# A change to a kernel

A Trainium2 kernel in raw Bass. Each change is traced through the code before it is run; then its result is given, and at the end why.

## The inputs

From the reference program:

~~~python
kernel_name = 'mk_xattn_ffn_d4_seqx_r8_c213b9'
~~~

The reference program's inputs, by name, type and shape:

~~~text
x: float32 [32, 64, 128]
ctx_1024: float32 [32, 64, 128]
_lenS2: int32 [32]
mask_BxS2_bk0: bool [32, 64]
L0_xattn_igate_w: float32 [4, 384]
L0_xattn_igate_b: float32 [4]
L0_xattn_fgate_w: float32 [4, 384]
L0_xattn_fgate_b: float32 [4]
L0_xattn_out_w: float32 [128]
L0_ffn_router_w: float32 [8, 128]
L0_ffn_w1: float32 [8, 256, 128]
L0_ffn_b1: float32 [8, 256]
L0_ffn_w2: float32 [8, 128, 256]
L0_ffn_b2: float32 [8, 128]
L1_xattn_Wq: float32 [128, 1024]
L1_xattn_Wk: float32 [128, 1024]
L1_xattn_Wv: float32 [128, 1024]
L1_xattn_Wo: float32 [1024, 128]
L1_xattn_q_norm_w: float32 [64]
L1_xattn_k_norm_w: float32 [64]
L1_ffn_gate_w: float32 [8, 128]
L1_ffn_up_w: float32 [8, 128, 128]
L1_ffn_up_b: float32 [8, 128]
L1_ffn_down_w: float32 [8, 128, 128]
L1_ffn_down_b: float32 [8, 128]
L1_ffn_sh_up_w: float32 [128, 128]
L1_ffn_sh_up_b: float32 [128]
L1_ffn_sh_down_w: float32 [128, 128]
L1_ffn_sh_down_b: float32 [128]
L2_xattn_sa_wq: float32 [128, 1024]
L2_xattn_sa_wk: float32 [128, 1024]
L2_xattn_sa_wv: float32 [128, 1024]
L2_xattn_sa_wo: float32 [1024, 128]
L2_xattn_sa_bo: float32 [128]
L2_xattn_ca_wq: float32 [128, 1024]
L2_xattn_ca_wk: float32 [128, 1024]
L2_xattn_ca_wv: float32 [128, 1024]
L2_xattn_ca_wo: float32 [1024, 128]
L2_xattn_ca_bo: float32 [128]
L2_xattn_ln1_g: float32 [128]
L2_xattn_ln1_b: float32 [128]
L2_xattn_ln2_g: float32 [128]
L2_xattn_ln2_b: float32 [128]
L2_xattn_ln3_g: float32 [128]
L2_xattn_ln3_b: float32 [128]
L2_xattn_fc1_w: float32 [128, 512]
L2_xattn_fc1_b: float32 [512]
L2_xattn_fc2_w: float32 [512, 128]
L2_xattn_fc2_b: float32 [128]
L2_ffn_ternary_weight: int32 [128, 128]
L2_ffn_bias: float32 [128]
L2_ffn_act_scale: float32 []
L3_xattn_Wq: float32 [128, 128]
L3_xattn_bq: float32 [128]
L3_xattn_Wk: float32 [128, 128]
L3_xattn_bk: float32 [128]
L3_xattn_Wv: float32 [128, 128]
L3_xattn_bv: float32 [128]
L3_xattn_Wo: float32 [128, 128]
L3_xattn_bo: float32 [128]
L3_ffn_W_in: float32 [128, 512]
L3_ffn_b_in: float32 [512]
L3_ffn_W_out: float32 [512, 128]
L3_ffn_b_out: float32 [128]
~~~

## The kernel

This version passes the check below. Parts that the changes do not touch are left out, as marked.

~~~python
from contextlib import ExitStack
import concourse.bass as bass
from concourse import mybir
F32 = mybir.dt.float32
I32 = mybir.dt.int32
U32 = mybir.dt.uint32
U8 = mybir.dt.uint8
ALU = mybir.AluOpType
ACT = mybir.ActivationFunctionType
AX = mybir.AxisListType.X
ABSMAX = bass.bass_isa.ReduceOp.absmax
P = 128
B, S, D = 32, 64, 128
T = B * S
TILES = T // P
PAIRS = TILES // 2
# ... lines 17 to 23 left out
SECTIONS = [
# ... lines 25 to 31 left out
    ("l3_wq", 128), ("l3_wk", 128), ("l3_wv", 128), ("l3_wo", 128), ("l3_qkvb", 3),
# ... lines 33 to 35 left out
ROWS = ["out_w", "sa_bo", "ca_bo", "ln1_g", "ln1_b", "ln2_g", "ln2_b", "ln3_g", "ln3_b", "fc2_b",
        "tern_b", "l3_bo", "l3_bout"]
class Stage:
    def __init__(self, index, units, before, sems, reps=PAIRS, ring=6, shift=0, banks=None):
# ... lines 40 to 73 left out
def build_program(nc, wpack, x_in, ctxT_in, rows_in, moeb_in, lens_in, mask_in, tern_in, scale_in, out,
                  layers=8):
    es = ExitStack()
    with es:
# ... lines 78 to 86 left out
        def w(name):
            a, n = wcol[name]
            return W[:, a:a + n]
        x_all = sb("x_all", [P, TILES, D])
        xT_all = sb("xT_all", [P, T])
        ctxT_all = sb("ctxT_all", [P, T])
        tok_all = sb("tok_all", [P, TILES, D])
        neg_len = sb("neg_len", [P, T])
        neg_mask = sb("neg_mask", [P, T])
        rows = sb("rows", [P, len(ROWS), D])
        moeb = sb("moeb", [9, 2, D])
        ternw = sb("ternw", [P, D])
# ... lines 99 to 101 left out
        xn = sb("xn", [P, 2, D])
        xr = sb("xr", [P, 2, D])
        st = sb("st", [P, 2, 6])
        mv = sb("mv", [P, 2, 2])
        var = sb("var", [P, 2])
        rstd = sb("rstd", [P, 2])
# ... lines 108 to 130 left out
        eps = sb("eps", [P, 1])
# ... lines 132 to 134 left out
        ybank = bank(6)[:, 0:PT].rearrange("p (u d) -> p u d", u=2)
# ... lines 136 to 138 left out
        tern_i = work[:, 11008:11008 + D].bitcast(I32)
        def row(name, n=2):
            i = ROWS.index(name)
            return rows[:, i:i + 1, :].to_broadcast([P, n, D])
        def pair(ap3, p):
            return ap3[:, bass.ds(2 * p, 2), :]
# ... lines 145 to 158 left out
        xn_ready = sem("xn_ready")
# ... lines 160 to 163 left out
        var_ready = sem("var_ready")
# ... lines 165 to 232 left out
        banks3 = {"s00": 2, "s01": 3, "s10": 0, "s11": 1, "o": 4, "qk": 5, "p00": 2, "p01": 3, "v": 4, "p10": 0,
                  "p11": 1, "o_last": 4}
        queries1, first2, second2 = [("qk", "a")], [("s00", "v"), ("s01", "v")], [("s10", "v"), ("s11", "v")]
        turned3 = [("p00", "a"), ("p01", "a"), ("v", "v"), ("p10", "a"), ("p11", "a")]
        att3.pro = stage(queries1 + first2, 1, banks=banks3)
        att3.one = stage(second2 + queries1 + turned3 + first2, 1, banks=banks3)
        att3.body = stage([("o", "v")] + second2 + queries1 + turned3 + first2, PAIRS - 2, banks=banks3)
        att3.epi = stage([("o", "v")] + second2 + turned3 + [("o_last", "v")], 1, banks=banks3)
        hid3 = stage([(f"up{c}", "a") for c in range(4)], PAIRS // 2)
        out3 = stage([])
        plan = {0: [], 1: [lstm], 2: [moe0], 3: [att1], 4: [moe1], 5: [satt, catt, ffn2], 6: [tern], 7: [att3],
                8: [hid3, out3]}
        run = [s for k in range(layers + 1) for s in plan[k]]
        weight_group = {lstm: 0, moe0: 1, att1: 2, moe1: 3}
        class Handoff:
            def __init__(self, name, n):
                self.sem, self.n = sem(name), n
            def at(self, p, k):
                return self.sem, p * self.n + k
        main = (st[:], mv[:], var[:], rstd[:])
        inner = (small[:, 0:12].rearrange("p (u n) -> p u n", u=2), small[:, 12:16].rearrange("p (u n) -> p u n", u=2),
# ... lines 254 to 260 stand in the diff
            v.drain()
# ... lines 262 to 274 stand in the diff
        for s in [first] + run:
            per = {ffn2: 2, lstm: 1}.get(s, 1)
            if s in (hid3, out3):
                per = 0
            roots[s] = (count, per)
            count += 4 if s is first else per * PAIRS
        def root(s, p, k):
            return p * roots[s][1] + (roots[s][0] + k)
        def take_root(g, s, p, k):
            take_root_of(g, root(s, p, k), main)
        def take_root_of(g, value, held):
            g.wait_ge(var_ready, value)
            _, _, var, rstd = held
            g.tensor_tensor(rstd, var, nhalf[:, 0:2], ALU.pow).then_inc(rstd_ready, 1)
        def store_normed(v, s, p):
            pass
        def turn_normed(pe, g, read=None):
            pe.wait_ge(xn_ready, g)
            pe.wait_ge(xt_stored, g)
            for u in range(2):
                ins = pe.transpose(xtbank[:, u * P:(u + 1) * P], xn[:, u, :], ident[:])
                if read and u == 0:
                    ins.then_inc(read, 1)
            ins.then_inc(xt_filled, 1)
# ... lines 299 to 304 left out
        def g_of(s, p):
            return p + PAIRS * stages_run.index(s)
# ... lines 307 to 339 left out
        normed = (xn, xr)
# ... lines 341 to 363 left out
        def first_vector(v):
            def stats(c):
                v.wait_ge(x_in_done[c // 2], 16)
                for t in range(4 * c, 4 * c + 4):
                    v.bn_stats(st16[:, t, :], x_all[:, t, :])
# ... lines 369 to 372 left out
                v.tensor_scalar(var16[:, 4 * c:4 * c + 4], mv16[:, 4 * c:4 * c + 4, 1], 1e-5, None, ALU.add) \
                    .then_inc(var_ready, 1)
            def apply(p):
# ... lines 376 to 378 left out
                for u in range(2):
                    t = 2 * p + u
                    ins = v.tensor_scalar(normed[p % 2][:, u, :], x_all[:, t, :], mv16[:, t, 0:1], rstd16[:, t:t + 1],
                                          ALU.subtract, ALU.mult)
                ins.then_inc(xn_ready, 1)
# ... lines 384 to 404 left out
            v.scalar_tensor_tensor(out=lstm_center.rearrange("p (h e) -> p h e", h=4),
                                   in0=quarter[:, :, None].to_broadcast([P, 4, 32]), scalar=-1.0 / 32,
# ... lines 407 to 409 left out
            v.tensor_scalar(lstm_ow.rearrange("p (u d) -> p u d", u=2), row("out_w"), 1.0, None, ALU.add) \
# ... lines 411 to 418 left out
            v.tensor_tensor(neg_len[:].rearrange("p (b k) -> p b k", k=S),
                            iseq[:, None, :].to_broadcast([P, B, S]),
                            lensf[:, :, None].to_broadcast([P, B, S]), ALU.is_ge)
# ... lines 422 to 431 left out
        def first_tensor(pe):
# ... lines 433 to 451 left out
            for p in range(PAIRS):
                pe.wait_ge(xn_ready, p + 1)
# ... lines 454 to 467 left out
        def lstm_tensor(pe):
# ... lines 469 to 526 left out
            for p in range(PAIRS):
# ... lines 528 to 534 left out
                if p >= 2:
                    turn_normed(pe, g_of(s, p) - 1)
        def lstm_tensor_late(pe):
            turn_normed(pe, g_of(lstm, PAIRS - 1))
        def lstm_scalar(act):
# ... lines 540 to 549 left out
            act.activation(lstm_z, rows_bank[:, PT:2 * PT], ACT.Identity, bias=w("gate_bias")[0:64, 1:2])
            act.activation(lstm_ig, rows_bank[:, 0:PT], ACT.Identity, bias=w("gate_bias")[0:64, 0:1]) \
# ... lines 552 to 556 left out
            act.activation(lstm_e, lstm_e, ACT.Ln, bias=1.0).then_inc(ln_made, 1)
# ... lines 558 to 576 left out
        def lstm_vector(v, opening):
# ... lines 578 to 604 left out
            def scale(p):
# ... lines 606 to 608 left out
                v.tensor_tensor(lstm_n[p % 2].rearrange("p (g e) -> p g e", e=32),
                                bank(s.bank(f"n{p}"))[:, 0:264].rearrange("p (g e) -> p g e", e=33)[:, :, 0:32],
                                lstm_hq[:, :, None].to_broadcast([P, 8, 32]), ALU.mult).then_inc(dve_emptied, 1)
                v.drain().then_inc(scaled.sem, 1)
            def residual(p):
                v.wait_ge(*weighted.at(p, 1))
                v.tensor_tensor(pair(x_all, p), lstm_w[p % 2], pair(x_all, p), ALU.add)
                v.drain()
                norm_stats(v, pair(x_all, p))
            def ending(p):
                v.wait_ge(xt_filled, g_of(s, p) + BUMP)
                norm_apply(v, pair(x_all, p), xn, root(s, p, 1)).then_inc(xn_ready, 1)
# ... lines 621 to 624 left out
            v.scalar_tensor_tensor(out=lstm_lf, in0=lstm_z, scalar=0.0, in1=lstm_e, op0=ALU.min, op1=ALU.subtract)
# ... lines 626 to 629 left out
            v.tensor_tensor(lstm_g, lstm_ig, lstm_cs, ALU.subtract).then_inc(g_made, 1)
# ... lines 631 to 633 left out
            for f in range(2):
                v.tensor_tensor(lstm_rhs[32:64, f, :, :, :],
                                lstm_G[32:64, P * f:P * f + P].rearrange("p (b q) -> p b q", b=2)[:, :, None, :]
                                .to_broadcast([32, 2, 4, S]),
                                neg_hsel[32:64, None, :, None].to_broadcast([32, 2, 4, S]), ALU.mult) \
# ... lines 639 to 658 left out
        def lstm_pool(g):
            s = lstm
            def queries(p):
# ... lines 662 to 664 left out
                g.tensor_tensor(lstm_q[p % 2], cols(xT_all, p)[:, None, :].to_broadcast([P, 2, PT]),
                                qmask[:, :, None].to_broadcast([P, 2, PT]), ALU.mult)
                g.drain().then_inc(staged, 1)
            def spread(p):
                g.wait_ge(g_made, 1)
                f, t = p // 4, 2 * (p % 4)
                g.tensor_tensor(lstm_lhs[0:32, 2 * p:2 * p + 2, :],
                                lstm_g[0:32, None, P * f:P * f + P].to_broadcast([32, 2, P]),
                                tsel[0:32, t:t + 2, None].to_broadcast([32, 2, P]), ALU.mult)
                g.drain().then_inc(lhs_made.sem, 1)
            def selectors(f, lo, hi):
                g.tensor_copy(lstm_lhs[64:128, 8 * f + lo:8 * f + hi, :].rearrange("p t (b k) -> p (t b) k", b=2),
                              ident[64:128, None, 64:128].to_broadcast([64, 2 * (hi - lo), S]))
                g.drain()
                g.tensor_copy(lstm_lhs[32:64, 8 * f + lo:8 * f + hi, :],
                              tsel[32:64, lo:hi, None].to_broadcast([32, hi - lo, P]))
                g.drain()
            g.wait_ge(selectors_made, 1)
            g.tensor_copy(lstm_rhs[64:128].rearrange("p f b h q -> p (f b h) q"),
                          causal[64:128, None, :].to_broadcast([64, 16, S]))
            g.drain()
            g.tensor_copy(lstm_rhs[0:32].rearrange("p f b h q -> p (f b) h q"),
                          hsel[0:32, None, :, None].to_broadcast([32, 4, 4, S]))
# ... lines 688 to 721 left out
        def moe(s):
# ... lines 723 to 726 left out
            dnw = w("m0_down").rearrange("p (c f) -> p c f", f=D)
            def tensor(pe):
# ... lines 729 to 735 left out
                def part(ring, i, p):
                    g = g_of(s, p)
                    pe.wait_ge(staged, g + 1 - PAIRS)
                    for name in ring.names:
# ... lines 740 to 758 left out
                        else:
# ... lines 760 to 762 left out
                            for u in range(2):
                                for e in range(2):
                                    for c in range(2):
                                        k = 2 * (2 * j + e) + c
                                        ins = pe.matmul(bk[:, (2 * u + e) * D:(2 * u + e + 1) * D],
# ... lines 768 to 774 left out
                        if name == "down2":
                            turn_normed(pe, g)
                        if name == "down3":
                            pe.wait_ge(*ring.emptied(i, "combT"))
                            for u in range(2):
                                ins = pe.matmul(ybank[:, u, :], combT[0:8, u * P:(u + 1) * P], moeb[0:8, 0, :],
# ... lines 781 to 788 left out
            def scalar(act):
                def part(ring, i, p):
                    for name in ring.names:
# ... lines 792 to 801 left out
                        for c in range(2):
                            ins = act.activation(hT[:, 2 * j + c, :], bank(ring.bank(name))[:, c * PT:(c + 1) * PT],
                                                 ACT.Gelu, bias=w("m0_upb")[:, 2 * j + c:2 * j + c + 1])
# ... lines 805 to 814 left out
            def sort(v, ring, i, p):
# ... lines 816 to 822 left out
                v.tensor_tensor(ds8, mx8, mx8[:, :, 0:1].to_broadcast([P, 2, 8]), ALU.subtract) \
# ... lines 824 to 828 left out
            def weigh(v, p):
# ... lines 830 to 834 left out
                v.tensor_tensor(wtop, es8[:, :, 0:2], tsum[:, :, None].to_broadcast([P, 2, 2]), ALU.mult)
# ... lines 836 to 843 left out
            def add_up(v, p):
                for u in range(2):
                    v.reduce_sum(xr[:, u, :], prod[:, u, :, :].rearrange("p e d -> p d e"), AX)
                v.drain()
                v.tensor_tensor(pair(x_all, p), xr[:], pair(x_all, p), ALU.add)
                v.drain()
                v.wait_ge(y_filled, p + yb(s))
                v.tensor_tensor(pair(x_all, p), ybank, pair(x_all, p), ALU.add)
                v.drain()
                norm_stats(v, pair(x_all, p))
            def ending(v, p):
                v.wait_ge(xt_filled, g_of(s, p) + BUMP)
                norm_apply(v, pair(x_all, p), xn, root(s, p, 1)).then_inc(xn_ready, 1)
            def vector(v):
                def combine(ring, i, p):
                    v.drain()
                    for name in ring.names[1:]:
# ... lines 861 to 870 left out
                        for u in range(2):
                            ins = v.tensor_tensor(prod[:, u, 2 * j:2 * j + 2, :], bk[:, u, :, :],
                                                  comb[:, u, 2 * j:2 * j + 2, None].to_broadcast([P, 2, D]), ALU.mult)
# ... lines 874 to 893 left out
        def moe_shared(s):
# ... lines 895 to 899 left out
            dnw = w("m1_down").rearrange("p (c f) -> p c f", f=D)
# ... lines 901 to 937 left out
            def tensor(pe, follow):
                def down(p, k, scaled):
# ... lines 940 to 943 left out
                    for u in range(2):
                        pe.matmul(ybank[:, u, :], combT4[k][0:9, u * P:(u + 1) * P], moeb[0:9, 1, :],
                                  start=True, stop=False)
                        for e in (8, 0, 1, 2, 3, 4, 5, 6, 7):
                            ins = pe.matmul(ybank[:, u, :], hidden[k][:, e, u * P:(u + 1) * P], dnw[:, e, :],
                                            start=False, stop=(e == 7))
                    ins.then_inc(y_filled, 1)
                def part(ring, i, p, k, loop=False):
# ... lines 952 to 984 left out
                    if loop or p > 1:
                        turn_normed(pe, g_of(s, p) - 1)
                    elif p == 0:
                        turn_normed(pe, g_of(s, 0))
                    if ring is s.epi:
# ... lines 990 to 992 left out
                        turn_normed(pe, g_of(s, p))
                steps1(pe, part)
            def scalar(act, follow):
                act.preload_act_table(ACT.Silu)
                def part(ring, i, p, k, loop=False):
                    act.wait_ge(banks_filled, ring.filled(i, "combT"))
                    act.activation(combT4[k], bank(ring.bank("combT"))[:, 0:PT], ACT.Copy).then_inc(act_emptied, 1)
                    for j in range(5):
                        act.wait_ge(banks_filled, ring.filled(i, f"up{j}"))
                        for c in range(2 * j, min(2 * j + 2, 9)):
                            ins = act.activation(hidden[k][:, c, :],
                                                 bank(ring.bank(f"up{j}"))[:, (c % 2) * PT:(c % 2 + 1) * PT],
                                                 ACT.Silu, bias=w("m1_upb")[:, c:c + 1])
# ... lines 1006 to 1014 left out
            def vector_steps(v):
                def sort(ring, i, p):
# ... lines 1017 to 1023 left out
                    v.tensor_tensor(ds8, mx8, mx8[:, :, 0:1].to_broadcast([P, 2, 8]), ALU.subtract) \
# ... lines 1025 to 1030 left out
                    v.tensor_tensor(chosen, iota8[:, None, 0:8].to_broadcast([P, 4, 8]),
                                    idx4[:, :, None].to_broadcast([P, 4, 8]), ALU.is_equal)
                def weigh(p):
# ... lines 1034 to 1041 left out
                    v.tensor_tensor(wtop, es8[:, :, 0:2], tsum[:, :, None].to_broadcast([P, 2, 2]), ALU.mult)
                    v.drain()
                    v.tensor_tensor(chosen, chosen, wtop4[:, :, None].to_broadcast([P, 4, 8]), ALU.mult)
                    v.drain()
                    v.tensor_tensor(comb4[:, :, :, 0:8], chosen2[:, :, 0, None, :].to_broadcast([P, 2, 4, 8]),
                                    chosen2[:, :, 1, None, :].to_broadcast([P, 2, 4, 8]), ALU.add) \
# ... lines 1048 to 1055 left out
                def sum_up(p):
                    v.wait_ge(y_filled, p + yb(s))
                    v.tensor_tensor(pair(x_all, p), ybank, pair(x_all, p), ALU.add).then_inc(y_taken.sem, 1)
                    v.drain()
                    norm_stats(v, pair(x_all, p))
                def ending(p):
                    v.wait_ge(xt_filled, g_of(s, p) + BUMP)
                    norm_apply(v, pair(x_all, p), xn, root(s, p, 1))
                    v.drain()
                    v.tensor_tensor(pair(tok_all, p), xn[:], row("sa_bo"), ALU.add).then_inc(xn_ready, 1)
# ... lines 1066 to 1077 left out
                def head():
# ... lines 1079 to 1083 left out
                    v.tensor_copy(sel, tsum[:, :, None].to_broadcast([P, 2, P]))
# ... lines 1085 to 1088 left out
                def main():
# ... lines 1090 to 1094 left out
                return head, main
# ... lines 1096 to 1115 left out
        def soft_in(v, s, i, p, u, neg, h):
            every = sm[:, u, :].rearrange("p (g k) -> p g k", k=S)
            if neg is not None:
                for half in range(2):
                    v.wait_ge(banks_filled, s.filled(i, f"s{u}{half}"))
                    v.tensor_tensor(sm[:, u, 512 * half:512 * half + 512].rearrange("p (c k) -> p c k", k=P),
                                    bank(s.bank(f"s{u}{half}")).rearrange("p (c k) -> p c k", k=P),
                                    cols(neg, p)[:, None, u * P:(u + 1) * P].to_broadcast([P, 4, P]), ALU.add) \
# ... lines 1124 to 1127 left out
                v.tensor_tensor(every, every, mxs[:, u, :, None].to_broadcast([P, 16, S]), ALU.subtract) \
# ... lines 1129 to 1135 left out
            for half in range(2):
                v.tensor_tensor(every[:, 8 * half:8 * half + 8, :],
                                bank(s.bank(f"s{u}{half}")).rearrange("p (g k) -> p g k", k=S),
                                mxs[:, u, 8 * half:8 * half + 8, None].to_broadcast([P, 8, S]), ALU.subtract) \
# ... lines 1140 to 1144 left out
        def soft_out(v, p, u, h):
# ... lines 1146 to 1151 left out
            v.tensor_tensor(every, every, rs[:, u, :, None].to_broadcast([P, 16, S]), ALU.mult) \
# ... lines 1153 to 1167 left out
        def attention(tag, s, wq, wk, wv, wo, group, neg, end):
# ... lines 1169 to 1174 left out
            wo = w(wo).rearrange("p (c f) -> p c f", f=D)
# ... lines 1176 to 1216 left out
            def make_gains(v):
# ... lines 1218 to 1222 left out
                for m in range(4):
                    ins = v.tensor_copy(head_sum[:, m, :, 2 * m:2 * m + 2], parity[:, None, :].to_broadcast([P, 2, 2]))
                ins.then_inc(gains_made, 1)
            def project(pe, ring, i, p, c):
                wt, src = (wq, xT_all) if c < 4 else (wk, ctxT_all)
                settle(pe)
                pe.wait_ge(*first_free(ring, i, f"qk{c}"))
                for j in range(2):
                    ins = pe.matmul(bank(ring.bank(f"qk{c}"))[:, j * PT:(j + 1) * PT],
                                    wt[:, 2 * (c % 4) + j, :], cols(src, p), start=True, stop=True)
# ... lines 1233 to 1295 left out
            def tensor(pe, follow):
# ... lines 1297 to 1332 left out
                def result(taken):
                    for u in range(2):
# ... lines 1335 to 1337 left out
                        for c in range(8):
                            ins = pe.matmul(ybank[:, u, :], oT[:, u, c, :], wo[:, c, :], start=(c == 0),
                                            stop=(c == 7))
                    ins.then_inc(y_filled, 1)
                def part(ring, i, p, last=True):
# ... lines 1343 to 1363 left out
                    if ring is s.body:
                        roots_spread(pe, ring, i, p + 1, 1)
                        values(pe, ring, i, p + 1)
                        turn_normed(pe, g_of(s, p), inputs_used)
                    else:
                        turn_normed(pe, g_of(s, p))
# ... lines 1370 to 1381 left out
            def head_roots_made(act, ring, i):
                act.wait_ge(banks_filled, ring.filled(i, "sums"))
                act.activation(head_roots, bank(ring.bank("sums"))[:, 0:PT], ACT.Ln, bias=eps[:, 0:1],
# ... lines 1385 to 1471 left out
        def plain_attention(tag, s, wq, wk, wv, wo, source, neg, end):
            h = {k: Handoff(f"{tag}_{k}", 2) for k in ("arg", "exp", "prob")}
            wq, wk, wv = (w(n).rearrange("p (c f) -> p c f", f=P) for n in (wq, wk, wv))
            wo = w(wo).rearrange("p (c f) -> p c f", f=D)
# ... lines 1476 to 1488 left out
            def project(pe, ring, i, p):
                pe.wait_ge(xt_stored, g_of(s, p) + 2 - PAIRS)
                for c in range(8):
                    wt, src = (wq, xT_all) if c < 4 else (wk, keys_all)
                    settle(pe)
                    pe.wait_ge(*ring.bank_free(i, f"qk{c}"))
                    for j in range(2):
                        ins = pe.matmul(bank(ring.bank(f"qk{c}"))[:, j * PT:(j + 1) * PT],
                                        wt[:, 2 * (c % 4) + j, :], cols(src, p), start=True, stop=True)
                    ins.then_inc(banks_filled, 1)
            def projected(act, ring, i):
                for c in range(8):
                    act.wait_ge(banks_filled, ring.filled(i, f"qk{c}"))
                    dst = (qT if c < 4 else kT)[:, 2 * (c % 4):2 * (c % 4) + 2, :]
                    act.activation(dst.rearrange("p c t -> p (c t)"), bank(ring.bank(f"qk{c}")), ACT.Copy) \
# ... lines 1504 to 1511 left out
            def tensor(pe, follow):
# ... lines 1513 to 1555 left out
                def result(ring, i, prefix):
                    for u in range(2):
                        settle(pe)
                        pe.wait_ge(*ring.emptied(i, f"{prefix}o{u}1"))
                        for c in range(8):
                            ins = pe.matmul(ybank[:, u, :], oT[:, u, c, :], wo[:, c, :], start=(c == 0),
                                            stop=(c == 7))
                    ins.then_inc(y_filled, 1)
                def part(ring, i, p):
# ... lines 1565 to 1590 left out
                    turn_normed(pe, g_of(s, p))
# ... lines 1592 to 1631 left out
            def vector(v, follow):
                def softmax_in(ring, i, p):
                    for u in range(2):
                        for half in range(2):
                            v.wait_ge(banks_filled, ring.filled(i, f"s{u}{half}"))
                            v.tensor_tensor(sm[:, u, 512 * half:512 * half + 512].rearrange("p (c k) -> p c k", k=P),
                                            bank(ring.bank(f"s{u}{half}")).rearrange("p (c k) -> p c k", k=P),
                                            cols(neg, p)[:, None, u * P:(u + 1) * P].to_broadcast([P, 4, P]), ALU.add) \
                                .then_inc(dve_emptied, 1)
                    v.drain()
                    for u in range(2):
                        every = sm[:, u, :].rearrange("p (g k) -> p g k", k=S)
                        v.reduce_max(mxs[:, u, :], every, AX)
                        v.drain()
                        v.tensor_tensor(every, every, mxs[:, u, :, None].to_broadcast([P, 16, S]), ALU.subtract) \
                            .then_inc(h["arg"].sem, 1)
                def part(ring, i, p):
                    v.drain()
                    softmax_in(ring, i, p)
                    soft_out(v, p, 0, h)
                    soft_out(v, p, 1, h)
                    if ring is not s.one:
                        end[0](v, s, p - 1)
                        end[1](v, s, p - 1)
                    elif hid3 in run:
                        (weight_scales if s is satt else quantise_weights)(v)
                steps2(v, part)
                v.drain()
                follow(v)
# ... lines 1661 to 1668 stand in the diff
                v.tensor_tensor(pair(x_all, p), ybank, pair(x_all, p), ALU.add)
                v.drain()
                norm_stats(v, pair(x_all, p))
            def second_part(v, s, p):
                v.wait_ge(xt_filled, g_of(s, p) + BUMP)
                norm_apply(v, pair(x_all, p), xn, root(s, p, 1)).then_inc(xn_ready, 1)
            return first_part, second_part
# ... lines 1676 to 1688 stand in the diff
            for u in range(2):
                v.scalar_tensor_tensor(t[:, u, :], t[:, u, :], mv[:, u, 0:1], rows[:, ROWS.index(gain), :],
                                       ALU.subtract, ALU.mult)
        def end_decoder(gain, shift, bias):
            def first_part(v, s, p, read=None):
                v.wait_ge(y_filled, p + yb(s))
                ins = v.tensor_tensor(xr[:], ybank, pair(tok_all, p), ALU.add)
                if read:
                    ins.then_inc(read, 1)
                v.drain()
                norm_stats(v, xr)
                centred_scaled(v, xr, main, gain)
            def second_part(v, s, p):
                v.drain()
                v.wait_ge(xt_filled, g_of(s, p) + BUMP)
                v.wait_ge(rstd_ready, root(s, p, 1))
                for u in range(2):
                    ins = v.scalar_tensor_tensor(xn[:, u, :], xr[:, u, :], rstd[:, u:u + 1],
                                                 rows[:, ROWS.index(shift), :], ALU.mult, ALU.add)
                ins.then_inc(xn_ready, 1)
                if s is catt:
                    v.tensor_tensor(pair(x_all, p), pair(x_all, p), row("ln3_b"), ALU.add)
                v.drain()
                v.tensor_tensor(pair(tok_all, p), xn[:], row(bias), ALU.add)
            return first_part, second_part
# ... lines 1714 to 1716 left out
        xd = work[:, 8192:8192 + 2 * D].rearrange("p (u d) -> p u d", u=2)
# ... lines 1718 to 1730 left out
        def bias_row(pe, y, name):
            pe.matmul(y, ones[:], rows[0:1, ROWS.index(name), :], start=True, stop=False)
# ... lines 1733 to 1739 left out
        def ffn_tensor(pe):
# ... lines 1741 to 1747 left out
            def ternary(p):
                settle(pe)
                pe.wait_ge(*tern_ready.at(p, 1))
                for u in range(2):
                    bias_row(pe, tbank[:, u, :], "tern_b")
# ... lines 1753 to 1756 left out
            turn_normed(pe, g_of(s, 0))
            ffn_up(pe, 1)
            down(1)
            turn_normed(pe, outer_turn(0))
# ... lines 1761 to 1763 left out
            turn_normed(pe, outer_turn(1))
            with pe.Fori(2, PAIRS - 1) as p:
                ffn_up(pe, p + 1)
                turn_normed(pe, tern_turn(p - 2))
                ternary(p - 1)
                down(p + 1)
                turn_normed(pe, outer_turn(p))
            att3_queries(pe, att3.pro, 0, 0)
            turn_normed(pe, tern_turn(PAIRS - 3))
            ternary(PAIRS - 2)
            turn_normed(pe, outer_turn(PAIRS - 1))
            att3_scores(pe, att3.pro, 0, 0, 0)
            turn_normed(pe, tern_turn(PAIRS - 2))
            ternary(PAIRS - 1)
        def up_product(pe, s, p, weights, src):
            wv = weights.rearrange("p (c f) -> p c f", f=P)
            for j in range(2):
                pe.wait_ge(*s.bank_free(p, f"up{j}"))
                for i in range(2):
                    ins = pe.matmul(bank(s.bank(f"up{j}"))[:, i * PT:(i + 1) * PT], wv[:, 2 * j + i, :], src[:],
                                    start=True, stop=True)
                ins.then_inc(banks_filled, 1)
        def down_product(pe, weights, hidden, y=None):
            y = ybank if y is None else y
            wv = weights.rearrange("p (c f) -> p c f", f=D)
# ... lines 1789 to 1795 left out
        def ffn_scalar(act):
            s = ffn2
            def hidden(p):
                for j in range(2):
                    act.wait_ge(banks_filled, s.filled(p, f"up{j}"))
                    for i in range(2):
                        ins = act.activation(ffn_hT[:, 2 * j + i, :], bank(s.bank(f"up{j}"))[:, i * PT:(i + 1) * PT],
                                             ACT.Gelu, bias=w("fc1b")[:, 2 * j + i:2 * j + i + 1])
                    ins.then_inc(act_emptied, 1)
            def store_rounded(p):
                act.wait_ge(xt_filled, outer_turn(p) + BUMP)
                act.activation(tz, xtbank, ACT.Identity, bias=actscale[:, 2:3], scale=actscale[:, 1:2]) \
# ... lines 1808 to 1828 left out
        def ffn_vector(v):
            s = ffn2
            def product_added(p):
                v.wait_ge(y_filled, p + yb(s))
                v.tensor_tensor(xd, ybank, pair(tok_all, p), ALU.add).then_inc(y_read.sem, 1)
                v.drain()
                norm_stats(v, xd, inner)
                centred_scaled(v, xd, inner, "ln3_g")
            def stream_added(p):
                v.drain()
                v.wait_ge(rstd_ready, inner_root(p))
                for u in range(2):
                    here = x_all[:, bass.ds(2 * p + u, 1), :]
                    v.scalar_tensor_tensor(here, xd[:, u:u + 1, :], inner[3][:, u:u + 1], here, ALU.mult, ALU.add)
                v.drain()
                norm_stats(v, pair(x_all, p))
            def outer(p):
                v.wait_ge(xt_filled, outer_turn(p) - 1 + BUMP)
                norm_apply(v, pair(x_all, p), xn, outer_root(p)).then_inc(xn_ready, 1)
            def clipped(p):
                v.wait_ge(xt_stored, outer_turn(p) + 1)
                v.tensor_scalar(tz, tz, ROUND, -127.0, ALU.subtract, ALU.max)
                v.drain()
                v.tensor_scalar(tz, tz, 127.0, actscale[:, 0:1], ALU.min, ALU.mult).then_inc(tern_ready.sem, 1)
            def ternary_added(p):
                v.drain()
                v.wait_ge(*tern_filled.at(p, 1))
                v.tensor_tensor(pair(x_all, p), tbank, pair(x_all, p), ALU.add)
                v.drain()
                norm_stats(v, pair(x_all, p), third)
            def last_norm(p):
                v.wait_ge(xt_filled, tern_turn(p) - 1 + BUMP)
                norm_apply(v, pair(x_all, p), xn, tern_root(p), third).then_inc(xn_ready, 1)
# ... lines 1862 to 1882 left out
            v.tensor_copy(vx[:, :, 16:18], parity[:, None, :].to_broadcast([P, 32, 2]))
# ... lines 1884 to 1889 left out
        def ffn_pool(g):
            take_root_of(g, inner_root(0), inner)
            take_root_of(g, outer_root(0), main)
            with g.Fori(1, PAIRS) as p:
                take_root_of(g, inner_root(p), inner)
                take_root_of(g, outer_root(p), main)
# ... lines 1896 to 1905 left out
        o3T = work[:, 1792:2048]
# ... lines 1907 to 1910 left out
        end3 = end_residual("l3_bout")
# ... lines 1912 to 1958 left out
        def att3_tensor(pe):
            s = att3
            def heads(ring, i, p, name):
                settle(pe)
                pe.wait_ge(*h3["values"].at(p, 1))
                settle(pe)
                pe.wait_ge(*att3_free(ring, i, name))
                settle(pe)
                for u in range(2):
                    for hp in range(8):
                        for b in range(2):
                            a = (8 * u + hp) * 18
                            ins = pe.matmul(bank(ring.bank(name))[b * S:(b + 1) * S, a:a + 18],
                                            pT[:, u, hp, b * S:(b + 1) * S], vx5[:, u, b, hp, :],
                                            start=True, stop=True)
                ins.then_inc(banks_filled, 1)
            def heads_turned(ring, i, source):
                settle(pe)
                pe.wait_ge(*ring.emptied(i, source))
                for u in range(2):
                    ins = pe.transpose(obank[:, u * P:(u + 1) * P], o3[:, u, :], ident[:])
                ins.then_inc(turned_filled.sem, 1)
            def result(p):
# ... lines 1982 to 1988 stand in the diff
                pe.wait_ge(staged, g_of(s, p) + 1 - PAIRS)
                settle(pe)
                pe.wait_ge(*att3_free(ring, i, "v"))
                settle(pe)
                for c in range(4):
                    for half in range(2):
                        ins = pe.matmul(bank(ring.bank("v"))[half * S:(half + 1) * S, c * D:(c + 1) * D],
                                        cs[:, c * S:(c + 1) * S], w("l3_wv"), start=True, stop=True)
                ins.then_inc(banks_filled, 1)
            def part(ring, i, p, turn):
                if ring is s.body:
                    pe.wait_ge(*ring.emptied_before(i, "p11"))
                elif ring is s.epi:
                    pe.wait_ge(*s.body.emptied(PAIRS - 3, "p11"))
                if ring is not s.one:
                    heads(ring, i, p - 1, "o")
                att3_scores(pe, ring, i, p, 1)
                if ring is not s.one:
                    heads_turned(ring, i, "o")
                if ring is not s.epi:
                    settle(pe)
                    att3_queries(pe, ring, i, p + 1)
                settle(pe)
                att3_probs_turned(pe, ring, i, p, 0)
                if ring is not s.one:
                    result(p - 1)
                if turn:
                    settle(pe)
                    turn_normed(pe, g_of(s, p) - 1)
                settle(pe)
                values(ring, i, p)
                if ring is s.one:
                    turn_normed(pe, g_of(s, p))
                settle(pe)
                att3_probs_turned(pe, ring, i, p, 1, inputs_used)
                if ring is not s.epi:
# ... lines 2025 to 2033 stand in the diff
            part(s.body, 0, 1, False)
            with pe.Fori(2, PAIRS - 1) as p:
                part(s.body, p - 1, p, True)
            part(s.epi, 0, PAIRS - 1, True)
        def att3_queries_taken(act, ring, i):
            act.wait_ge(banks_filled, ring.filled(i, "qk"))
            bk = bank(ring.bank("qk"))
            act.activation(q3, bk[:, 0:PT], ACT.Identity, bias=w("l3_qkvb")[:, 0:1])
            act.activation(k3, bk[:, PT:2 * PT], ACT.Identity, bias=w("l3_qkvb")[:, 1:2]) \
                .then_inc(act_emptied, 1)
        def att3_scalar(act):
            s = att3
            def heads_taken(p):
                act.wait_ge(*turned_filled.at(p, 1))
                act.activation(o3T, obank, ACT.Identity, bias=w("l3_qkvb")[:, 2:3]).then_inc(turned_taken.sem, 1)
            def part(ring, i, p, turn):
                soft_exp(act, p, 0, 8.0 ** -0.5, h3)
                if ring is not s.one:
                    heads_taken(p - 1)
                if ring is not s.epi:
                    att3_queries_taken(act, ring, i)
                store_probs(act, ring, i, 0)
                soft_exp(act, p, 1, 8.0 ** -0.5, h3)
                if turn:
# ... lines 2058 to 2063 left out
                    heads_taken(p)
            part(s.one, 0, 0, False)
            part(s.body, 0, 1, False)
            with act.Fori(2, PAIRS - 1) as p:
                part(s.body, p - 1, p, True)
            part(s.epi, 0, PAIRS - 1, True)
        def att3_pool(g, ring, i):
            g.wait_ge(*ring.emptied(i, "qk"))
            for u in range(2):
                g.tensor_tensor(kx[:, 2 * u:2 * u + 2, :, :],
                                k3[:, u * P:(u + 1) * P].rearrange("p (b k) -> p b k", b=2)[:, :, None, :]
                                .to_broadcast([P, 2, 8, S]),
                                headmask8[:, None, :, None].to_broadcast([P, 2, 8, S]), ALU.mult) \
                    .then_inc(h3["spread"].sem, 1)
        def att3_vector(v):
            s = att3
            def divided(ring, i, name):
                v.wait_ge(banks_filled, ring.filled(i, name))
                heads = bank(ring.bank(name))[:, 0:288].rearrange("p (g n) -> p g n", n=18)
                v.reciprocal(rs3, heads[:, :, 16:18])
                v.drain()
                v.tensor_tensor(o3.rearrange("p u (c a e) -> p (u c) a e", a=2, e=8),
# ... lines 2086 to 2092 stand in the diff
                                parity[:, None, :, None].to_broadcast([P, 32, 2, 8]), ALU.mult) \
                    .then_inc(dve_emptied, 1)
                v.drain().then_inc(h3["values"].sem, 1)
            def part(ahead, j, ring, i, p, turn):
                v.drain()
                soft_in(v, ahead, j, p, 0, None, h3)
                divided(ring, i, "o")
                if turn:
                    end3[1](v, s, p - 2)
                soft_in(v, ring, i, p, 1, None, h3)
                end3[0](v, s, p - 1)
                values(ring, i, p)
            values(s.one, 0, 0)
            part(s.one, 0, s.body, 0, 1, False)
            with v.Fori(2, PAIRS - 1) as p:
                part(s.body, p - 2, s.body, p - 1, p, True)
            part(s.body, PAIRS - 3, s.epi, 0, PAIRS - 1, True)
            end3[1](v, s, PAIRS - 2)
            divided(s.epi, 0, "o_last")
            end3[0](v, s, PAIRS - 1)
            end3[1](v, s, PAIRS - 1)
        hid = work[:, 0:4 * T].rearrange("p (c t) -> p c t", c=4)
        hqs = [work[:, 4 * T + 1024 * k:4 * T + 1024 * k + 4 * PT].rearrange("p (c t) -> p c t", c=4) for k in range(2)]
        wsc = w("m0_up")[:, 0:1536]
        q_ready = Handoff("q_ready", 1) if layers == 8 else None
        hq_ready = Handoff("hq_ready", 1) if layers == 8 else None
        amax_asked = sem("amax_asked")
        amax_given = sem("amax_given")
        LAST = PAIRS * (len(run) - 1)
        def round16(v, ap, src, sc):
            v.tensor_scalar(ap, src, sc, ROUND, ALU.mult, ALU.add)
            v.drain()
            return v.tensor_scalar(ap, ap, ROUND, -32768.0, ALU.subtract, ALU.max)
        def hid3_tensor(pe):
            s = hid3
            turn_normed(pe, LAST)
            wv = w("l3_in").rearrange("p (c f) -> p c f", f=P)
            for d in range(PAIRS // 2):
                pe.wait_ge(q_ready.sem, d + 1)
                for c in range(4):
                    pe.wait_ge(*s.bank_free(d, f"up{c}"))
                    pe.matmul(bank(s.bank(f"up{c}")), wv[:, c, :], xT_all[:, 2 * PT * d:2 * PT * d + 2 * PT],
                              start=True, stop=True).then_inc(banks_filled, 1)
        def hid3_scalar(act):
            s = hid3
            act.preload_act_table(ACT.Gelu)
            store_turned(act, LAST, PAIRS - 1)
            for d in range(PAIRS // 2):
                for c in range(4):
                    act.wait_ge(banks_filled, s.filled(d, f"up{c}"))
                    act.activation(hid[:, c, 2 * PT * d:2 * PT * d + 2 * PT], bank(s.bank(f"up{c}")), ACT.Gelu,
                                   bias=w("l3_inb")[:, c:c + 1]).then_inc(act_emptied, 1)
# ... lines 2145 to 2157 left out
        def quantise_weights(v):
            wo4 = w("l3_out").rearrange("p (c f) -> p c f", f=D)
# ... lines 2160 to 2163 left out
            scales(v, amax[:, 4:8], amax[:, 8:12], amax[:, 12:16], 127.0)
            v.tensor_scalar(w("l3_in"), w("l3_in"), ROUND, None, ALU.add)
            for c in range(4):
                v.tensor_scalar(wo4[:, c, :], wo4[:, c, :], amax[:, 8 + c:9 + c], ROUND, ALU.mult, ALU.add)
            v.drain()
            v.tensor_scalar(w("l3_in"), w("l3_in"), ROUND, -128.0, ALU.subtract, ALU.max)
            v.tensor_scalar(w("l3_out"), w("l3_out"), ROUND, -128.0, ALU.subtract, ALU.max)
            v.drain()
            for c in range(4):
                v.tensor_scalar(wo4[:, c, :], wo4[:, c, :], 127.0, amax[:, 12 + c:13 + c], ALU.min, ALU.mult)
            v.tensor_scalar(w("l3_in"), w("l3_in"), 127.0, None, ALU.min)
            v.drain()
            v.tensor_tensor(w("l3_in"), w("l3_in"), inv, ALU.mult)
        def columns_max(g):
            g.wait_ge(weights_in[4], 16)
            g.partition_all_reduce(wsc[:, 0:512], w("l3_in"), P, ABSMAX).then_inc(amax_given, 1)
        def hid3_vector(v):
            s = hid3
            early = T - PT
            v.wait_ge(xt_stored, LAST)
            v.tensor_reduce(amax[:, 4:5], xT_all[:, 0:early], AX, ALU.max, apply_absolute_value=True)
            v.wait_ge(xt_stored, LAST + 1)
            v.tensor_reduce(amax[:, 5:6], xT_all[:, early:T], AX, ALU.max, apply_absolute_value=True)
            v.drain()
            v.tensor_reduce(amax[:, 0:1], amax[:, 4:6], AX, ALU.max).then_inc(amax_asked, 1)
            v.wait_ge(amax_given, 2)
            scales(v, amax[:, 1:2], amax[:, 2:3], amax[:, 3:4], 32767.0)
            def quantised(d):
                part = xT_all[:, 2 * PT * d:2 * PT * d + 2 * PT]
                round16(v, part, part, amax[:, 2:3])
                v.drain()
                v.tensor_scalar(part, part, 32767.0, amax[:, 3:4], ALU.min, ALU.mult).then_inc(q_ready.sem, 1)
            def maxima(d):
                for c in range(4):
                    v.wait_ge(*s.emptied(d, f"up{c}"))
                    v.tensor_reduce(small[:, 4 * d + c:4 * d + c + 1], hid[:, c, 2 * PT * d:2 * PT * d + 2 * PT], AX,
                                    ALU.max, apply_absolute_value=True)
            quantised(0)
            quantised(1)
            for d in range(PAIRS // 2):
                maxima(d)
                if d + 2 < PAIRS // 2:
                    quantised(d + 2)
            v.drain()
            v.tensor_reduce(amax[:, 0:1], small[:, 0:16], AX, ALU.max).then_inc(amax_asked, 1)
            v.wait_ge(amax_given, 3)
            scales(v, amax[:, 1:2], amax[:, 2:3], amax[:, 3:4], 32767.0)
        def hid3_pool(g):
            g.wait_ge(amax_asked, 1)
            g.partition_all_reduce(amax[:, 1:2], amax[:, 0:1], P, ABSMAX).then_inc(amax_given, 1)
# ... lines 2214 to 2222 left out
        def out3_tensor(pe):
            wv = w("l3_out").rearrange("p (c f) -> p c f", f=D)
            for u in range(2):
                pe.wait_ge(hq_ready.sem, u + 1)
                for c in range(4):
                    ins = pe.matmul(ybank[:, u, :], hqs[0][:, c, u * P:(u + 1) * P], wv[:, c, :], start=(c == 0),
                                    stop=(c == 3))
            ins.then_inc(y_filled, 1)
            for p in range(1, PAIRS):
                pe.wait_ge(hq_ready.sem, p + 2)
                down_product(pe, w("l3_out"), hqs[p % 2], (ybank, xtbank.rearrange("p (u d) -> p u d", u=2))[p % 2])
        def out3_vector(v):
# ... lines 2235 to 2240 left out
            def rounding(p):
                v.wait_ge(*hq_scaled.at(p - 1, 1))
                v.tensor_scalar(hqs[p % 2], hid[:, :, PT * p:PT * p + PT], ROUND, ROUND, ALU.add, ALU.subtract)
                v.drain()
                v.tensor_scalar(hqs[p % 2], hqs[p % 2], -32768.0, 32767.0, ALU.max, ALU.min).then_inc(hq_ready.sem, 1)
            def output(p):
                v.wait_ge(y_filled, p + yb(s))
                y = (ybank, xtbank.rearrange("p (u d) -> p u d", u=2))[p % 2]
                v.scalar_tensor_tensor(pair(x_all, p), y, amax[:, 3:4], pair(x_all, p), ALU.mult, ALU.add) \
# ... lines 2250 to 2307 left out
        def _(sp):
            for i in range(2):
                sp.dma_start(x_all[:, 8 * i:8 * i + 8, :],
# ... lines 2311 to 2325 left out
            if layers < 8:
                sp.wait_ge(xn_ready, PAIRS * len(stages_run))
                sp.dma_start(out.rearrange("(t p) d -> p t d", p=P), x_all[:]).then_inc(out_stored, 16)
                sp.wait_ge(out_stored, 16)
            else:
                with sp.Fori(0, PAIRS) as p:
                    sp.wait_ge(out_ready, p + 1)
                    sp.dma_start(out[bass.ds(PT * p, PT), :].rearrange("(u p) d -> p u d", p=P),
                                 pair(x_all, p)).then_inc(out_stored, 16)
                sp.wait_ge(out_stored, 16 * PAIRS)
        @block.gpsimd
        def _(g):
            def first_root(c):
                g.wait_ge(var_ready, c + 1)
# ... lines 2340 to 2470 left out
        def _(v):
            v.memset(parity[:], 0.0)
            v.memset(eps[:], 1e-5)
# ... lines 2474 to 2508 left out
def pack(i):
# ... lines 2510 to 2514 left out
    parts = {
# ... lines 2516 to 2535 left out
        "l3_wo": a["L3_xattn_Wo"].T, "l3_qkvb": np.stack([a["L3_xattn_bq"], a["L3_xattn_bk"], a["L3_xattn_bv"]], axis=1),
        "l3_in": a["L3_ffn_W_in"], "l3_inb": a["L3_ffn_b_in"].reshape(4, P).T, "l3_out": chunks(a["L3_ffn_W_out"], 4),
    }
    rows = {"out_w": "L0_xattn_out_w", "sa_bo": "L2_xattn_sa_bo", "ca_bo": "L2_xattn_ca_bo", "fc2_b": "L2_xattn_fc2_b",
            "tern_b": "L2_ffn_bias", "l3_bo": "L3_xattn_bo", "l3_bout": "L3_ffn_b_out"}
    for k in "123":
        rows[f"ln{k}_g"], rows[f"ln{k}_b"] = f"L2_xattn_ln{k}_g", f"L2_xattn_ln{k}_b"
    moeb = np.zeros((9, 2, D), np.float32)
# ... lines 2544 to 2546 left out
    ctx = a["ctx_1024"].reshape(T, D)
    return {
        "wpack": np.concatenate([parts[n] for n, _ in SECTIONS], axis=1),
        "x_in": a["x"].reshape(T, D), "ctxT_in": ctx.T,
# ... lines 2551 to 2555 left out
def kernel(**inputs):
# ... lines 2557 to 2562 left out
    out = nc.dram_tensor("out", (T, D), F32, kind="ExternalOutput").ap()
    build_program(nc, *aps, out, layers=LAYERS)
    r = run_bass_kernel_spmd(nc, [arrays], core_ids=[0])
    return r.results[0]["out"].reshape(B, S, D)
~~~

## The check

Each version is built for the chip and then run in the instruction-level simulator with its race detector on. The run must end, and the outputs must be finite and agree with the reference within bounds. A version can fail by a data race, a semaphore race, a deadlock, NaN or inf, wrong values, a read of memory that it has not written, or a refusal by the build. The simulator fills memory that was never written with NaN and refuses most reads of bytes that still belong to an earlier tile.

## Change 1, to the kernel above

~~~diff
--- before.py
+++ after.py
@@ -254,7 +254,7 @@
                  small[:, 16:18], small[:, 18:20])
         third = (small[:, 64:76].rearrange("p (u n) -> p u n", u=2), small[:, 76:80].rearrange("p (u n) -> p u n", u=2),
                  small[:, 80:82], small[:, 82:84])
-        def norm_stats(v, src, held=main):
+        def norm_stats(v, src, held=main, shared=False):
             st, mv, var, _ = held
             for u in range(2):
                 v.bn_stats(st[:, u, :], src[:, u, :])
@@ -262,13 +262,16 @@
             for u in range(2):
                 v.bn_aggr(mv[:, u, :], st[:, u, :])
             v.drain()
-            v.tensor_scalar(var, mv[:, :, 1], 1e-5, None, ALU.add).then_inc(var_ready, 1)
+            if shared:
+                v.tensor_tensor(var, mv[:, :, 1], eps[:].to_broadcast([P, 2]), ALU.add).then_inc(var_ready, 1)
+            else:
+                v.tensor_scalar(var, mv[:, :, 1], 1e-5, None, ALU.add).then_inc(var_ready, 1)
         def norm_apply(v, src, dst, value, held=main):
             _, mv, _, rstd = held
             v.wait_ge(rstd_ready, value)
             for u in range(2):
-                ins = v.tensor_scalar(dst[:, u, :], src[:, u, :], mv[:, u, 0:1], rstd[:, u:u + 1],
-                                      ALU.subtract, ALU.mult)
+                ins = v.scalar_tensor_tensor(dst[:, u, :], src[:, u, :], mv[:, u, 0:1],
+                                             rstd[:, u:u + 1].to_broadcast([P, D]), ALU.subtract, ALU.mult)
             return ins
         roots = {}
         count = 0
@@ -1661,8 +1664,6 @@
                 end[0](v, s, PAIRS - 1, y_read.sem if s is catt else None)
                 end[1](v, s, PAIRS - 1)
             return tensor, scalar, vector, None, (tensor_head, scalar_head, None)
-        def keep_stream(v, p, bias):
-            v.tensor_tensor(pair(x_all, p), xr[:], row(bias), ALU.add)
         def end_in_place():
             def first_part(v, s, p):
                 v.wait_ge(y_filled, p + yb(s))
@@ -1676,13 +1677,13 @@
         def end_residual(bias):
             def first_part(v, s, p):
                 v.wait_ge(y_filled, p + yb(s))
-                v.tensor_tensor(xr[:], ybank, pair(x_all, p), ALU.add)
-                v.drain()
-                keep_stream(v, p, bias)
-                norm_stats(v, xr)
+                v.tensor_tensor(pair(x_all, p), ybank, pair(x_all, p), ALU.add)
+                v.drain()
+                norm_stats(v, pair(x_all, p), shared=True)
             def second_part(v, s, p):
                 v.wait_ge(xt_filled, g_of(s, p) + BUMP)
-                norm_apply(v, xr, xn, root(s, p, 1)).then_inc(xn_ready, 1)
+                norm_apply(v, pair(x_all, p), xn, root(s, p, 1)).then_inc(xn_ready, 1)
+                v.tensor_tensor(pair(x_all, p), pair(x_all, p), row(bias), ALU.add)
             return first_part, second_part
         def centred_scaled(v, t, held, gain):
             _, mv, _, _ = held
@@ -1982,7 +1983,8 @@
                 settle(pe)
                 pe.wait_ge(*turned_taken.at(p, 1))
                 for u in range(2):
-                    ins = pe.matmul(ybank[:, u, :], o3T[:, u * P:(u + 1) * P], w("l3_wo"), start=True, stop=True)
+                    bias_row(pe, ybank[:, u, :], "l3_bo")
+                    ins = pe.matmul(ybank[:, u, :], o3T[:, u * P:(u + 1) * P], w("l3_wo"), start=False, stop=True)
                 ins.then_inc(y_filled, 1)
             def values(ring, i, p):
                 settle(pe)
@@ -2025,9 +2027,9 @@
                     settle(pe)
                     att3_scores(pe, ring, i, p + 1, 0)
                 else:
-                    turn_normed(pe, g_of(s, p))
                     pe.wait_ge(*ring.emptied(i, "p11"))
                     heads(ring, i, p, "o_last")
+                    turn_normed(pe, g_of(s, p))
                     heads_turned(ring, i, "o_last")
                     result(p)
             part(s.one, 0, 0, False)
@@ -2086,7 +2088,6 @@
                                 heads[:, :, 0:16].rearrange("p g (a e) -> p g a e", a=2),
                                 rs3[:, :, :, None].to_broadcast([P, 16, 2, 8]), ALU.mult).then_inc(dve_emptied, 1)
             def values(ring, i, p):
-                v.tensor_tensor(pair(x_all, p), pair(x_all, p), row("l3_bo"), ALU.add)
                 v.wait_ge(banks_filled, ring.filled(i, "v"))
                 v.tensor_tensor(vx[:, :, 0:16].rearrange("p g (a e) -> p g a e", a=2),
                                 bank(ring.bank("v")).rearrange("p (g a e) -> p g a e", a=2, e=8),
~~~

### Trace

1. Hunks in order.
 - `norm_stats` gains `shared`; when it is set, var is `mv[:, :, 1]` plus `eps` broadcast to [P, 2], through `tensor_tensor`, still incrementing `var_ready`.
 - `norm_apply` becomes `scalar_tensor_tensor`, with rstd as a broadcast tensor stream. It touches every norm that calls it.
 - `keep_stream` is removed.
 - `end_residual`: the sum goes to `x_all` instead of `xr`. The stats read `x_all`. The second part normalises `x_all` into `xn` and then adds `l3_bout` to `x_all`.
 - `result`: a `bias_row` matmul with "l3_bo" opens each half of `ybank` (bank 6), and the product becomes `start=False`.
 - PE epilogue: `turn_normed(pe, g_of(s, p))` moves behind the p11 wait and `heads(..., "o_last")`.
 - Vector `values`: the `l3_bo` add to `x_all` goes.

2. `eps` is [P, 1], set by `v.memset(eps[:], 1e-5)` at the start of the Vector block. Its first use in `shared` is in att3, on the same engine, many drains later. `mv[:, :, 1]` is [P, 2] and var is [P, 2], all fp32 SBUF from partition 0. The `v.drain()` after `bn_aggr` orders mv. The increment count is one in either branch, so the `roots` values are unchanged.

3. `norm_apply` computes (src - mean) * rstd, the same formula in the same operand order. `rstd[:, u:u + 1]` is [P, 1] and is broadcast to [P, D], matching `src[:, u, :]`. The two SBUF inputs both start at partition 0, so the different-quadrant hang that the Trainium skill describes for two-input Vector instructions has no opening. Who writes rstd? Pool does, with `.then_inc(rstd_ready, 1)`, and `v.wait_ge(rstd_ready, value)` stays ahead of the read. Could Pool overwrite rstd early? `take_root_of` waits on `var_ready`, which Vector raises only in a later `norm_stats`, after the apply and its drains. The `inner` and `third` holdings have the same shapes.

4. Arithmetic of the residual. Before: values made x + bo, first_part made xr = y + x + bo, the norm was of xr, and the stream was xr + bout. After: y already holds bo, x_all = y + bo + x, the norm is of that, and then bout is added. Equal up to fp32 rounding. The question is whether the bias add can come before the norm read. In second_part `norm_apply(v, pair(x_all, p), xn, ...)` is issued first and the add second, so the norm sees the stream without bout.

5. Is the add a hazard against the two reads in front of it? Both are Vector instructions, and the Vector queue is strict FIFO. The Trainium skill says the next Vector operation does not start until the pipe empties; its warning concerns reading fresh writes, whereas here a later write follows an earlier read whose input has been consumed. The add itself reads `x_all` written by first_part, and `norm_stats` drains after that write. It reads no output of the norm.

6. Vector trips. `values(one, 0, 0)`; `part(body, 0, 1, False)` runs first_part(0). At p = 2: second_part(0), then first_part(1). At p = 4: second_part(2), first_part(3). At p = 6: second_part(4), first_part(5). Epilogue, p = 7: second_part(5), first_part(6), then second_part(6), `divided(o_last)`, first_part(7), second_part(7). Each second part touches the pair of the last first part, so mv and rstd belong to it. Main stats are not reused between them. `xr` is no longer needed.

7. Does anyone read `x_all` between the parts, or before bout lands? During att3 PE reads `xT_all`, `xn` and projections; the printed att3 code reads `x_all` only on Vector. Later, `output(p)` in out3 reads it on Vector, after hid3's several `v.drain()` lines. The SP store at full depth waits on `out_ready`. With `layers < 8` SP waits only on `xn_ready`, raised before the bout add, which would matter for a truncated build at layers 7; `kernel` passes `LAYERS`, whose value is not printed, and the full reference needs 8.

8. Removed `l3_bo` add: did something else rely on it? It carried no increment. The wait on `banks_filled` and the final `v.drain().then_inc(h3["values"].sem, 1)` remain. first_part(p) now reads the `x_all` left by `ternary_added`, which drains after its write.

9. PSUM accumulation in `result`. For u = 0: bias with `start=True, stop=False`, then the product with `start=False`. For u = 1: its start clears the whole bank's bits, but not the data, and the u = 0 group has already ended; so no open sum is lost. Shapes: `ones` as stationary and `rows[0:1, i, :]` as moving give [P, D], as in `ternary`, provided ones is [1, P], whose allocation is unprinted. Both operands were used by PE in `ternary(PAIRS - 1)`, ahead of att3's first `result`, so the rows load was already awaited there. `y_filled` is incremented once, by the last product.

10. Could the bias matmul overwrite `ybank` while Vector still reads y of the pair before? It sits after `pe.wait_ge(*turned_taken.at(p, 1))`. That follows ACT's `heads_taken`, which follows `heads_turned`, which waits for `divided`. For pair 3 `divided` stands after first_part(2) on Vector, and that first_part drains after reading ybank. The new write shares the product's wait, so that chain covers it.

11. The epilogue move, with p = 7. New PE order: wait p11 emptied, heads o_last, turn of g, heads_turned, result(7). Can a cycle form?
 - heads needs `h3["values"]` for pair 7, which Vector raises at the end of `part(epi)`, before second_part(6). No need for the turn there.
 - The turn needs `xn_ready` from second_part(6). That needs y of pair 6 from `result(6)`, issued earlier on PE, and the previous turn (`g - 1`), also earlier.
 - `divided(o_last)` waits for heads and comes after second_part(6) on Vector. PE's turn does not wait on it.
 - ACT must empty p11 without first needing the turn g. Lines 2058 to 2063 are left out; if the store of turn g stood ahead of the p11 copy, PE and ACT would block each other. The old order does not decide this. The six missing lines must hold the p11 copy and the turn stores, and `heads_taken(p)` closes the block, but their order is not printed. This stays as the residual doubt.

12. Does the move disturb PSUM? `o_last` is bank 4, guarded by `att3_free` inside heads as before. `xtbank` is guarded by `pe.wait_ge(xt_stored, g)` inside `turn_normed`. Its placement relative to obank is unprinted, and the turn-before-heads_turned order is the same as before. A turn right behind column-split products without `settle` also occurs in `part(s.one)` after `values`. second_part(7) waits for `xt_filled` of turn g, issued before heads_turned, so it is reached.

13. `keep_stream` has no printed caller left. Weighing: no certain fault found. The riskiest new access is the in-place bout add on `x_all`, closed by Vector's in-order issue after `norm_apply` and by the drains in `norm_stats`. The remaining doubts are a deadlock through the unprinted ACT order in the epilogue and, behind it, a race around the moved turn. The forecast is a pass.

Verdict before the run: it passes the check (chance of passing: 80 in 100).

### Result

The version failed with a data race.

~~~text
RaceCondition: Single-core race (core 0)
WRITE(x_all) without proper synchronization with prior op READ(x_all) which is DVE instruction #1658, but this WRITE is only synchronized with DVE instructions through #1656.
Prior Instruction I-2677 : DVE TensorScalarPtr out=[dt.float32@xn_set:[[256, 128], [1, 128]]] in=[dt.float32@x_all_set:R[DVE_tmp_2684][[2048, 128], [1, 128]], dt.float32@mv_set:[[4, 128], [1, 1]], dt.float32@rstd_set:[[2, 128], [0, 128]]] op0=AluOpType.subtract reverse0=False op1=AluOpType.mult reverse1=False apply_transpose=False is_tensor_scalar_addr=False is_scalar_tensor_tensor=True is_tensor_tensor_scan=False negate_second_output=False 
Current Instruction I-2693 : DVE TensorTensor out=[dt.float32@x_all_set:R[DVE_tmp_2684][[2048, 128], [1, 256]]] in=[dt.float32@x_all_set:R[DVE_tmp_2684][[2048, 128], [1, 256]], dt.float32@rows_set+1536:[[1664, 128], [0, 2], [1, 128]]] op=AluOpType.add 
~~~

## Trying a fix

The current instruction, I-2693, is the new `l3_bout` add in `second_part` of `end_residual`: it writes 256 elements per partition of `x_all`. The prior one, I-2677, is the `u == 0` instruction of `norm_apply`, DVE instruction #1658, which reads the first 128 of them. The write is synchronized only through #1656. Step 5 took in-order issue as enough, but no drain or wait stands between them; the drain in `norm_stats` came earlier. The change set this off by making `norm_apply` read `x_all` and overwriting the pair directly behind it. The `u == 1` read has the same gap. The repair must complete both reads before the add. A drain in front of it does so and still keeps bout out of the norm. The other printed callers of `norm_apply` show no such overwrite.

~~~diff
--- before.py
+++ after.py
@@ -1684,4 +1684,5 @@
                 v.wait_ge(xt_filled, g_of(s, p) + BUMP)
                 norm_apply(v, pair(x_all, p), xn, root(s, p, 1)).then_inc(xn_ready, 1)
+                v.drain()
                 v.tensor_tensor(pair(x_all, p), pair(x_all, p), row(bias), ALU.add)
             return first_part, second_part
~~~

The drain completes both `norm_apply` reads before the add writes their pair, so I-2693 is ordered after #1658. It waits on no other engine, adds no increment and takes no space, so the counts of `xn_ready` and `rstd_ready` stand. Later reads of that pair come behind further Vector drains. What the first fault may have hidden is the moved epilogue turn, whose Activation order is partly left out; the same block likely still stores it before `heads_taken`. Chance of passing: 87 in 100.

The patched version passed the check.

The run confirms that a drain ahead of the `l3_bout` add closes the reported race, with the rest of change 1 kept; the patched version was not run on a chip. It cures the fault at its place and gives up only the chance for the add to start before the norm has finished. The forecast's "likely" on the Activation order rests on left-out lines. The run ended, so the store of the moved turn does not stand ahead of the p11 copy, the order that step 11 found would block.

## Why change 1 failed

The deciding rule comes from the race detector: issue order on the Vector engine does not order a compute instruction's write after an earlier compute instruction's read. Before the change `keep_stream` wrote `x_all` while the norm read `xr`.

Harm on a chip is unsettled: the Trainium skill's Vector engine page measures stale same-engine reads after writes, says an instruction that is not held starts earlier, and its measurements there are not of a write after a read.

The trace in hindsight. Step 5 asked about the right pair and closed it wrongly: "the next Vector operation does not start until the pipe empties". The same page adds that a next instruction that is not held starts earlier. Concluding that a write after a read needs nothing was an assumption.

Step 4 likewise treated "is issued first" as completion, and step 13 named this very access but closed it by "Vector's in-order issue". The drains in `norm_stats` that step 13 also cites stand before the norm's read, so they cannot order it against the add.

The epilogue doubt of steps 11 and 13 did not show in the patched version, which keeps the moved `turn_normed` and passed the check.

To carry over. When a normalise step is changed to read the buffer that a following instruction updates in place, look between that read and the write for a drain, or for a wait that passes only once the read is complete, even on the same Vector queue. Drains that stand before the read do not count.
